# A change to a kernel

A Trainium2 kernel in raw Bass. Each change is traced through the code before it is run; then its result is given, and at the end why.

## The inputs

From the reference program:

~~~python
kernel_name = 'mk_seq_postln_d2_jaxref_r8_37ae21'
~~~

The reference program's inputs, by name, type and shape:

~~~text
L0_attn_x: float32 [4, 1024, 128]
L0_attn_t: float32 [512, 128]
L0_ffn_w_shared_in: float32 [128, 256]
L0_ffn_w_shared_out: float32 [128, 128]
L0_ffn_w1_shared: float32 [128, 256]
L0_ffn_w2: float32 [8, 128, 128]
L0_ffn_w_gate: float32 [128, 8]
L0_ffn_gate_bias: float32 [8]
L1_attn_phazor: float32 [128, 2]
L1_attn_phazor_init: float32 [128, 2]
L1_attn_last_conv_re: float32 [128]
L1_attn_last_conv_im: float32 [128]
L1_ffn_w_shared_in: float32 [128, 256]
L1_ffn_w_shared_out: float32 [128, 128]
L1_ffn_w1_shared: float32 [128, 256]
L1_ffn_w2: float32 [8, 128, 128]
L1_ffn_w_gate: float32 [128, 8]
L1_ffn_gate_bias: float32 [8]
~~~

## The kernel

This version passes the check below. Parts that the changes do not touch are left out, as marked.

~~~python
import numpy as np
import concourse.bass as bass
from concourse import mybir
from contextlib import ExitStack
F32 = mybir.dt.float32
ALU = mybir.AluOpType
ACT = mybir.ActivationFunctionType
AX = mybir.AxisListType
ADD, SUB, MUL = ALU.add, ALU.subtract, ALU.mult
P = 128
BATCH, TIME = 4, 1024
TAPS = 512
CHUNKS = TIME // P
WIDE = BATCH * P
HALF = WIDE // 2
GROUP = 512
TILES = GROUP // P
EXPERTS = 8
HALF_EXPERTS = EXPERTS // 2
EPS = 1e-5
FFT = 1536
BLOCKS = 6
ORDER = [3, 1, 5, 2, 4, 0]
ROOT = float(np.sqrt(3.0) / 2)
ROOT_P = float(1.0 / np.sqrt(P))
GROUPS = 2 * BATCH
UNITS = 2 * GROUPS
ROUTES = 2 * BATCH
NT = 2 * TILES
LAST = UNITS - 1
PARTS = 2
PART_TILES = TILES // PARTS
LOGITS = NT * EXPERTS
STRIP = 32
STRIPS = P // STRIP
STRIP_TOKENS = NT * P // STRIPS
DOUBLINGS = 10
SMALL_TABLES = 3
# ... lines 39 to 67 left out
def constants():
    return {
# ... lines 70 to 73 left out
        "rank": np.tile(np.arange(EXPERTS, 0, -1, dtype=np.float32), (P, 1, 1)),
    }
FWD = ["d06", "d24", "s15", "H", "re3", "V3", "d15", "A", "D", "B", "C", "re1", "re5", "V1", "V5",
       "E", "F", "G", "Em", "Ep", "Fm", "Fp", "V2", "V4", "re2", "re4", "k0", "k6"]
T_DVE = ["delta", "re3", "V3", "A", "C", "re1", "re5", "V1", "V5", "Em", "Ep", "Fm", "Fp", "re2", "re4",
         "k0", "k6"]
INV = ["a", "rm", "cc", "sm", "aR", "t2", "r", "g", "v", "uu", "p", "m", "gv", "s", "um",
       "e", "o", "ep", "t1", "q", "y3", "y0", "y6", "f", "qr", "qm", "w", "y1", "y5", "y7", "y2", "y4"]
U_READY = {1: "V1", 5: "V5", 3: "V3", 2: "re2", 4: "re4", 0: "k6"}
ROUTES_OF = [(0, 1), (2,), (3,), (4,), (5,), (6,), (7,)]
ROUTE_OF = {batch: r for r, batches in enumerate(ROUTES_OF) for batch in batches}
GATE_STEPS = 16
def gate_steps(r):
    return GATE_STEPS * r + (2 if r else 0)
PAIRS = [(0, 6), (2, 2), (1, 4), (3, 4)]
T_READY = {1: "V1", 5: "V5", 3: "V3", 2: "re2", 4: "re4", 0: "k6"}
def after(steps, name):
    return steps.index(name) + 1
TURNS = [(kind, half, i) for half in range(2) for kind in "fi" for i in range(BLOCKS)]
ROUTE_SLOT = {1: 1, 3: 2, 5: 3, 7: 4, 9: 5, 11: 6}
TURN_SLOT = {1: (4, 5), 2: (6, 7)}
# ... lines 95 to 104 left out
CH_TURN = {key: i for i, key in enumerate(channel_turns())}
def build(nc, d, out):
    ctx = ExitStack()
    with ctx:
        def sb(name, shape, dt=F32):
            return ctx.enter_context(nc.sbuf_tensor(name, shape, dt))
        def sem(name):
            return ctx.enter_context(nc.semaphore(name))
        xy = sb("xy", [P, CHUNKS, WIDE])
        y_all = xy[:].rearrange("p n (b c) -> p n b c", b=BATCH)
        def home(n, first=0, count=TILES):
            at = n % 2 * TILES + first
            return y_all[:, at:at + count, n % GROUPS // 2, :]
        first = sb("first", [P, 10240])
        second = sb("second", [P, 12288])
        third = sb("third", [P, 8704])
        def blocks(ap, n, size):
            return [ap[:, i * size:(i + 1) * size] for i in range(n)]
# ... lines 123 to 154 left out
        xT = [sb(f"xT{k}", [P, GROUP]) for k in range(GROUPS)]
        shifted, expo, key, pick = (sb(n, [P, 2 * NT, EXPERTS]) for n in ("shifted", "expo", "key", "pick"))
        gate = sb("gate", [P, 4, EXPERTS, TILES])
        gateT = [sb(f"gateT{i}", [4 * EXPERTS * TILES, P]) for i in range(2)]
        peak, total, rtotal, top, peak2, top2 = (sb(n, [P, 2 * NT]) for n in ("peak", "total", "rtotal", "top", "peak2", "top2"))
        junk = [xT[4 + e // 3][:, e % 3 * P:(e % 3 + 1) * P] for e in range(1 + EXPERTS)]
        ssq, ve, rs = ([sb(f"{n}{i}", [P, TILES]) for i in range(2)] for n in ("ssq", "ve", "rs"))
        ssq3, ve3, rs3 = ([sb(f"{n}{i}", [P, TILES]) for i in range(2)] for n in ("ssq3_", "ve3_", "rs3_"))
        stats1, sums1 = sb("stats1", [P, BATCH * NT, 6]), sb("sums1", [P, BATCH * NT, 2])
        nm1, dm1, qm1, se1, ve1, rs1, sh1 = (sb(n, [P, BATCH, NT])
                                             for n in ("nm1_", "dm1_", "qm1_", "se1_", "ve1_", "rs1_", "sh1_"))
        eps = sb("eps", [P, NT])
        half_neg, half_pos = sb("half_neg", [P, NT]), sb("half_pos", [P, 1])
        euler = sb("euler", [P, 1])
        phazor, phazor_init, last = sb("phazor", [P, 2]), sb("phazor_init", [P, 2]), sb("last", [P, 2])
# ... lines 170 to 174 left out
        ps = [ctx.enter_context(nc.psum_tensor(f"ps{i}", [P, GROUP], F32)) for i in range(8)]
# ... lines 176 to 183 left out
        def r_logit(r):
            return r_turned[r].rearrange("p (h j s) -> p j h s", h=2, j=STRIPS)[:, :, :, 0:EXPERTS]
        r_key, r_rest = route_ps[:, 0:2 * LOGITS], route_ps[:, 2 * LOGITS:4 * LOGITS]
        r_gateT = route_ps[:, 4 * LOGITS:4 * LOGITS + P]
        gates = nc.dram_tensor("gates", (ROUTES, 2 * EXPERTS * TILES, P), F32).ap()
# ... lines 189 to 197 left out
        products, spectra, z_block, z_kept = sem("products"), sem("spectra"), sem("z_block"), sem("z_kept")
        dve_inv = [sem(f"dve_inv{h}") for h in range(2)]
        pool_col, pool_tab, act_tab = sem("pool_col"), sem("pool_tab"), sem("act_tab")
        dve_ln1, pool_ln1, normed1 = sem("dve_ln1"), sem("pool_ln1"), sem("normed1")
        mean_found, centred = sem("mean_found"), sem("centred")
        ch_ready, ch_copied = sem("ch_ready"), sem("ch_copied")
# ... lines 204 to 217 left out
        T_KEPT = 2 * (BLOCKS - 1) + 1
        def spectra_after(half, i):
            return 2 * ((BLOCKS - 1) * half + i + 1)
        def x_turn(n):
            return CH_TURN[(1, n) if n < GROUPS else (3, n - GROUPS)] + 1
        LN1_STEPS = NT + 6
        SMALL_STEPS = 2 + 4 * (DOUBLINGS - 1) + 6 * SMALL_TABLES
        TABLE_STEPS = 2 * (DOUBLINGS - SMALL_TABLES) + 2
        block = ctx.enter_context(nc.Block())
        @block.sync
        def _(sp):
# ... lines 229 to 249 left out
            def write_gates(r):
                sp.wait_ge(gate_copied, r + 1)
                batches = ROUTES_OF[r]
                target = gates[batches[0]:batches[-1] + 1].rearrange("r a c -> (r a) c")
                sp.dma_start(target, gateT[r % 2][0:len(batches) * NT * EXPERTS]).then_inc(gate_written[r % 2], 16)
            def spread_part(n, r, g, part):
                first_row = (2 * g + part) * HALF_EXPERTS * TILES
# ... lines 257 to 293 left out
        def _(pe):
# ... lines 295 to 309 left out
            def bank_free(turn):
# ... lines 311 to 318 left out
                else:
                    pe.wait_ge(z_kept, 2 * (6 * half + i + 1))
            def transform_block(turn):
                kind, half, i = TURNS[turn]
                k = ORDER[i]
                bank_free(turn)
                if kind == "f":
                    pe.wait_ge(fwd_step[half], after(FWD, U_READY[k]))
                    matrix, source, done = fwd, u[half][k], x_block
                else:
                    if k:
                        pe.wait_ge(spectra, spectra_after(half, i))
                    else:
                        pe.wait_ge(products, 2 * (6 * half + i + 1))
                    matrix, source, done = inv, spec[half][k], z_block
                for o in range(2):
                    target = turn_ps[turn][:, o * HALF:(o + 1) * HALF]
                    if k == 0 and kind == "f":
                        last_ = mm(target, fwd[:, 0, 2 * o, :], source[o], start=True, stop=True)
                        continue
                    for q in range(2):
                        rows = prod[i % 2][q][:, o * HALF:(o + 1) * HALF] if k == 0 else source[q]
                        last_ = mm(target, matrix[:, k, 2 * o + q, :], rows, start=(q == 0), stop=(q == 1))
                last_.then_inc(done, 1)
            def channels(norm, k):
                turn = CH_TURN[(norm, k)]
                if norm == 1:
                    pe.wait_ge(normed1, k + 1)
                elif norm == 2:
                    pe.wait_ge(normed, k + 1)
                else:
                    pe.wait_ge(normed3, k + 1)
                if turn:
                    pe.wait_ge(ch_copied, turn)
                for t in range(TILES):
                    last_ = nc.tensor.transpose(to_ch[:, t * P:(t + 1) * P], home(k, t, 1).rearrange("p t c -> p (t c)"), ident[:])
                last_.then_inc(ch_ready, 1)
            def tokens3(m):
# ... lines 357 to 362 left out
                last_.then_inc(z_ready, 1)
            def logits(r):
                l = r // BATCH
                pe.wait_ge(ch_copied, x_turn(2 * r + 1))
                if r == 1:
                    pe.wait_ge(logits_kept, 1)
                elif r:
                    pe.wait_ge(gate_copied, ROUTE_OF[r])
                for j in range(STRIPS):
                    x = xT[2 * (r % BATCH) + j // 2]
                    last_ = mm(r_strips[STRIP * j:STRIP * (j + 1)], w_gate[l][:],
                               x[:, j % 2 * STRIP_TOKENS:(j % 2 + 1) * STRIP_TOKENS], start=True, stop=True)
                last_.then_inc(logits_done, 1)
            def turn_logits(r):
                pe.wait_ge(logits_kept, r + 1)
                for h in range(2):
                    last_ = nc.tensor.transpose(r_turned[r][:, h * P:(h + 1) * P], logit_rows[:, h * P:(h + 1) * P], ident[:])
                last_.then_inc(logits_turned, 1)
            def turn_gates(r):
                rows = len(ROUTES_OF[r]) * NT * EXPERTS
                pe.wait_ge(dve_gate, gate_steps(r + 1))
                nc.tensor.transpose(r_gateT[0:rows], gate[:].rearrange("p g e t -> p (g e t)")[:, 0:rows], ident[:]).then_inc(
                    gate_turned, 1)
            def hidden_shared(n):
                l, x = n // GROUPS, xT[n % GROUPS]
                pe.wait_ge(ch_copied, x_turn(n))
                if n == 0:
                    pe.wait_ge(z_kept, 12)
                else:
                    pe.wait_ge(silu_done, 2 * n)
                mm(gate_ps[:], w_sin[l][:, 0:P], x[:], start=True, stop=True).then_inc(gate_done, 1)
                if n:
                    pe.wait_ge(h_done, 2 * n - 1)
                mm(shared_ps[:], w_sin[l][:, P:2 * P], x[:], start=True, stop=True).then_inc(up_done, 1)
            def hidden_routed(n):
                l, x = n // GROUPS, xT[n % GROUPS]
                pe.wait_ge(silu_done, 2 * n + 1)
                mm(gate_ps[:], w_rin[l][:, 0:P], x[:], start=True, stop=True).then_inc(gate_done, 1)
                if n == 0:
                    pe.wait_ge(dve_gate, 4)
                if n == 1:
                    pe.wait_ge(h_done, 2)
                if n >= 2:
                    pe.wait_ge(scaled, EXPERTS * n)
                mm(routed_ps[:], w_rin[l][:, P:2 * P], x[:], start=True, stop=True).then_inc(up_done, 1)
            def tile_rows(target, n, t):
                l, at = n // GROUPS, slice(t * P, (t + 1) * P)
                mm(target[:, at], h_shared[n % 2][:, at], w_out[l][:, 0], start=True, stop=False)
                for e in range(EXPERTS):
                    if t == 0:
                        pe.wait_ge(scaled, EXPERTS * n + e + 1)
                    last_ = mm(target[:, at], hs[(EXPERTS * n + e) % 16][:, at], w_out[l][:, 1 + e], start=False,
                               stop=(e == EXPERTS - 1))
                return last_
            def experts(n, between):
                l = n // GROUPS
                pe.wait_ge(centred, (l + 1) * (1 + EXPERTS))
                if n >= 2:
                    pe.wait_ge(normed, n - 1)
                if n == 1:
                    pe.wait_ge(z_kept, 24)
                pe.wait_ge(h_done, 2 * n + 1)
                for t in range(TILES):
                    last_ = tile_rows(y_ps[n % 2], n, t)
                    if t == TILES - 1:
                        last_.then_inc(y_ready, 1)
                    for act_between in between.get(t, ()):
                        act_between()
            def last_experts():
                pe.wait_ge(normed, LAST - 1)
                pe.wait_ge(normed3, GROUPS)
                pe.wait_ge(h_done, 2 * LAST + 1)
                for part in range(PARTS):
                    for t in range(part * PART_TILES, (part + 1) * PART_TILES):
                        last_ = tile_rows(last_y[part], LAST, t)
                    last_.then_inc(y_ready, 1)
            def slot(n):
                if 2 <= n + 1 < UNITS:
                    hidden_shared(n + 1)
                if 0 <= n - 2 < GROUPS:
                    channels(2, n - 2)
                if n - 1 in ROUTE_SLOT:
                    turn_logits(ROUTES_OF[ROUTE_SLOT[n - 1]][0])
                if 2 <= n + 1 < UNITS:
                    hidden_routed(n + 1)
                if 0 <= n - 4 < GROUPS:
                    channels(3, n - 4)
                between = {t: [] for t in range(TILES)}
                if 0 <= n - 3 < GROUPS:
                    between[0].append(lambda: tokens3(n - 3))
                if n - 1 in ROUTE_SLOT:
                    between[1].append(lambda: turn_gates(ROUTE_SLOT[n - 1]))
                if n in TURN_SLOT:
                    between[2].append(lambda: channels(1, TURN_SLOT[n][0]))
                    between[3].append(lambda: channels(1, TURN_SLOT[n][1]))
                if n in ROUTE_SLOT:
                    between[3].append(lambda: logits(ROUTES_OF[ROUTE_SLOT[n]][0]))
                if n == LAST:
                    last_experts()
                else:
                    experts(n, between)
            def keep_running(count):
                for _ in range(count):
                    mm(to_ch[:, 0:HALF], idle_rows[:, 0:P], idle_rows, start=True, stop=True)
            pe.wait_ge(rows_set, 1)
            keep_running(8)
            pe.wait_ge(fwd_loaded[0], 16)
            filter_block(0)
            filter_block(1)
            pe.wait_ge(fwd_loaded[1], 16)
            filter_block(2)
            for turn in range(3):
                transform_block(turn)
            filter_block(3)
            pe.wait_ge(fwd_loaded[2], 16)
            filter_block(4)
            filter_block(5)
            for turn in range(3, 6):
                transform_block(turn)
            pe.wait_ge(inv_loaded, 16)
            for turn in range(6, 13):
                transform_block(turn)
            pe.wait_ge(const_loaded, 16 * 3)
            pe.wait_ge(weights_loaded[0], 16 * (5 + STRIPS))
            channels(1, 0)
            transform_block(13)
            channels(1, 1)
            transform_block(14)
            channels(1, 2)
            logits(0)
            channels(1, 3)
            turn_logits(0)
            logits(1)
            hidden_shared(0)
            turn_logits(1)
            transform_block(15)
            transform_block(16)
            hidden_routed(0)
            transform_block(17)
            turn_gates(0)
            transform_block(18)
            hidden_shared(1)
            transform_block(19)
            hidden_routed(1)
            for turn in range(20, 24):
                transform_block(turn)
            pe.wait_ge(weights_loaded[1], 16 * (5 + STRIPS))
            for n in range(UNITS):
                slot(n)
        @block.scalar
        def _(act):
            run = nc.scalar.activation
            act.dma_start(fwd[:, 1:4:2], d["fwd"][:, 1:4:2]).then_inc(fwd_loaded[0], 16)
            for b in (1, 3):
                for i, (n, step) in enumerate(PAIRS):
                    act.dma_start(y_all[:, n:n + step + 1:step, b], x_dram[:, n:n + step + 1:step, b]).then_inc(
                        x_loaded[b // 2][i], 16)
            act.dma_start(ident[:], d["ident"]).then_inc(const_loaded, 16)
            act.dma_start(centre[:], d["centre"]).then_inc(const_loaded, 16)
            act.dma_start(rank[:], d["rank"]).then_inc(const_loaded, 16)
            def keep_filter(i):
                k = ORDER[i]
                act.wait_ge(t_block, i + 1)
                if k == 0:
                    run(t_spec[:, 0:4], t_ps[i % 2][:].rearrange("p (a c) -> p a c", a=4), ACT.Copy).then_inc(t_kept, 1)
                    return
                at = 3 * k + 1
                run(t_spec[:, at:at + 2], t_ps[i % 2][:, 0:2 * P].rearrange("p (a c) -> p a c", a=2), ACT.Copy).then_inc(t_kept, 1)
                run(t_spec[:, at + 2], t_ps[i % 2][:, 0:P], ACT.Copy).then_inc(t_kept, 1)
            def keep_inverse(turn):
                _, half, i = TURNS[turn]
                act.wait_ge(z_block, 6 * half + i + 1)
                for o in range(2):
                    run(u[half][ORDER[i]][o], turn_ps[turn][:, o * HALF:(o + 1) * HALF], ACT.Copy).then_inc(z_kept, 1)
            def centre_weights(l):
                act.wait_ge(weights_loaded[l], 16 * (5 + STRIPS))
                for e in range(1 + EXPERTS):
                    run(junk[e], w_out[l][:, e], ACT.Copy, scale=-1.0 / P, accum_out=w_mean[l][:, e:e + 1]).then_inc(mean_found, 1)
                for e in range(1 + EXPERTS):
                    act.wait_ge(mean_found, l * (1 + EXPERTS) + e + 1)
                    run(w_out[l][:, e], w_out[l][:, e], ACT.Identity, bias=w_mean[l][:, e:e + 1]).then_inc(centred, 1)
            def normalise1(k):
                b, g = k // 2, k % 2
                act.wait_ge(pool_ln1, (b + 1) * 2)
                for t in range(TILES):
                    chunk = g * TILES + t
                    last_ = run(y_all[:, chunk, b, :], y_all[:, chunk, b, :], ACT.Identity,
                                bias=sh1[:, b, chunk:chunk + 1], scale=rs1[:, b, chunk:chunk + 1])
                last_.then_inc(normed1, 1)
            def copy_channels(norm, k):
                turn = CH_TURN[(norm, k)]
                act.wait_ge(ch_ready, turn + 1)
                if norm == 2:
                    if k >= 4:
                        act.wait_ge(driven, 2 * (k - 3))
                    target = x2T[k % 4]
                else:
                    if norm == 1 and k == GROUPS - 1:
                        act.wait_ge(scaled, EXPERTS)
                    target = xT[k][:]
                run(target, to_ch[:], ACT.Copy).then_inc(ch_copied, 1)
            def silu(n, kind):
                act.wait_ge(gate_done, 2 * n + kind + 1)
                if n:
                    act.wait_ge(h_done, 2 * n + kind - 1)
                run(sil[kind], gate_ps[:], ACT.Silu).then_inc(silu_done, 1)
            def keep_logits(r):
                act.wait_ge(logits_done, r + 1)
                if r == 1:
                    act.wait_ge(logits_turned, 1)
                run(logit_rows[:], r_strips, ACT.Identity, bias=bias[r // BATCH][:]).then_inc(logits_kept, 1)
            def exponentials(r):
                count = len(ROUTES_OF[r])
                act.wait_ge(dve_gate, gate_steps(r) + 2 * count)
                run(expo[:, 0:count * NT], shifted[:, 0:count * NT], ACT.Exp).then_inc(exp_done, 1)
            def copy_gates(r):
                act.wait_ge(gate_turned, r + 1)
                if r >= 2:
                    act.wait_ge(gate_written[r % 2], 16 * (r // 2))
                rows = len(ROUTES_OF[r]) * NT * EXPERTS
                run(gateT[r % 2][0:rows], r_gateT[0:rows], ACT.Copy).then_inc(gate_copied, 1)
            def tile(n, t):
                return home(n, t, 1).rearrange("p t c -> p (t c)")
            def squares(n):
                act.wait_ge(summed, n + 1)
                if n >= 2:
                    act.wait_ge(pool_ve, n - 1)
                for t in range(TILES):
                    last_ = run(tile(n, t), y_ps[n % 2][:, t * P:(t + 1) * P], ACT.Square, scale=ROOT_P,
                                accum_out=ssq[n % 2][:, t:t + 1])
# ... lines 593 to 605 left out
                last_.then_inc(squared, 1)
            def last_normalise(part):
                act.wait_ge(pool_rs, LAST + part + 1)
                for t in range(part * PART_TILES, (part + 1) * PART_TILES):
                    last_ = run(tile(LAST, t), last_y[part][:, t * P:(t + 1) * P], ACT.Copy, scale=rs[LAST % 2][:, t:t + 1])
                last_.then_inc(normed, 1)
            def squares3(m):
                act.wait_ge(z_added, m + 1)
                if m >= 2:
                    act.wait_ge(pool_ve3, m - 1)
                for t in range(TILES):
                    last_ = run(tile(m, t), to_tok3[:, t * P:(t + 1) * P], ACT.Square, scale=ROOT_P,
                                accum_out=ssq3[m % 2][:, t:t + 1])
                last_.then_inc(squared3, 1)
            def normalise3(m):
                act.wait_ge(pool_rs3, m + 1)
                for t in range(TILES):
                    last_ = run(tile(m, t), to_tok3[:, t * P:(t + 1) * P], ACT.Copy, scale=rs3[m % 2][:, t:t + 1])
                last_.then_inc(normed3, 1)
            def table_products(j):
                n, im = 1 << j, powers[:, j, 1:2]
                act.wait_ge(pool_tab, SMALL_STEPS)
                if j > SMALL_TABLES:
                    act.wait_ge(dve_tab, 2 * (j - SMALL_TABLES))
                run(cosT[:, n:2 * n], sinT[:, 0:n], ACT.Copy, scale=im).then_inc(act_tab, 1)
                run(sinT[:, n:2 * n], cosT[:, 0:n], ACT.Copy, scale=im).then_inc(act_tab, 1)
            def factor_products():
                act.wait_ge(dve_tab, TABLE_STEPS - 2)
                run(in_re, sinT[:], ACT.Copy, scale=phazor_init[:, 1:2]).then_inc(act_tab, 1)
                run(in_im, sinT[:], ACT.Copy, scale=phazor_init[:, 0:1]).then_inc(act_tab, 1)
            def slot(n):
                if n - 1 in ROUTE_SLOT:
                    keep_logits(ROUTES_OF[ROUTE_SLOT[n - 1]][0])
                if 2 <= n + 1 < UNITS:
                    silu(n + 1, 0)
                if 0 <= n - 2 < GROUPS:
                    copy_channels(2, n - 2)
                if 2 <= n + 1 < UNITS:
                    silu(n + 1, 1)
                if n - 1 in ROUTE_SLOT:
                    exponentials(ROUTE_SLOT[n - 1])
                if 0 <= n - 4 < GROUPS:
                    copy_channels(3, n - 4)
                if n:
                    squares(n - 1)
                if n == 1:
                    table_products(9)
                if n in TURN_SLOT:
                    normalise1(TURN_SLOT[n][0])
                if n:
                    normalise(n - 1)
                if n - 1 in ROUTE_SLOT:
                    copy_gates(ROUTE_SLOT[n - 1])
                if n == 1:
                    factor_products()
                if n in TURN_SLOT:
                    copy_channels(1, TURN_SLOT[n][0])
                    normalise1(TURN_SLOT[n][1])
                if 0 <= n - 3 < GROUPS:
                    squares3(n - 3)
                if n in TURN_SLOT:
                    copy_channels(1, TURN_SLOT[n][1])
                if 0 <= n - 3 < GROUPS:
                    normalise3(n - 3)
            for i in range(BLOCKS):
                keep_filter(i)
            centre_weights(0)
            for turn in range(6, 12):
                keep_inverse(turn)
            centre_weights(1)
            normalise1(0)
            normalise1(1)
            copy_channels(1, 0)
            normalise1(2)
            copy_channels(1, 1)
            normalise1(3)
            copy_channels(1, 2)
            keep_logits(0)
            copy_channels(1, 3)
            keep_logits(1)
            table_products(3)
            exponentials(0)
            silu(0, 0)
            silu(0, 1)
            copy_gates(0)
            table_products(4)
            keep_inverse(18)
            silu(1, 0)
            keep_inverse(19)
            table_products(5)
            silu(1, 1)
            keep_inverse(20)
            table_products(6)
            keep_inverse(21)
            table_products(7)
            keep_inverse(22)
            keep_inverse(23)
            table_products(8)
            for n in range(UNITS):
                slot(n)
            for part in range(PARTS):
                last_squares(part)
            for part in range(PARTS):
                last_normalise(part)
        @block.gpsimd
        def _(pool):
            tt, ts_ = nc.gpsimd.tensor_tensor, nc.gpsimd.tensor_scalar
            pool.dma_start(phazor[:], d["L1_attn_phazor"]).then_inc(param_loaded, 16)
            pool.dma_start(phazor_init[:], d["L1_attn_phazor_init"]).then_inc(param_loaded, 16)
            pool.dma_start(last[:, 0:1], d["L1_attn_last_conv_re"].rearrange("(p o) -> p o", o=1)).then_inc(param_loaded, 16)
            pool.dma_start(last[:, 1:2], d["L1_attn_last_conv_im"].rearrange("(p o) -> p o", o=1)).then_inc(param_loaded, 16)
            for l in range(2):
                nc.gpsimd.memset(w_gate[l][:], 0.0).then_inc(padded, 1)
                nc.gpsimd.memset(bias[l][:], 0.0).then_inc(padded, 1)
            nc.gpsimd.memset(half_neg[:], -0.5).then_inc(set_up, 1)
            nc.gpsimd.memset(eps[:], EPS).then_inc(set_up, 1)
            nc.gpsimd.memset(half_pos[:], 0.5).then_inc(set_up, 1)
            nc.gpsimd.memset(euler[:], float(np.e)).then_inc(set_up, 1)
            nc.gpsimd.memset(cosT[:, 0:1], 1.0).then_inc(pool_tab, 1)
            nc.gpsimd.memset(sinT[:, 0:1], 0.0).then_inc(pool_tab, 1)
            zr, zi = powers[:, :, 0], powers[:, :, 1]
            def decay():
                pool.wait_ge(param_loaded, 16 * 4)
                pool.wait_ge(set_up, 4)
                tt(col[:, 0:2], phazor[:], phazor[:], MUL).then_inc(pool_col, 1)
                pool.wait_ge(pool_col, 1)
                tt(col[:, 2:3], col[:, 0:1], col[:, 1:2], ADD).then_inc(pool_col, 1)
                pool.wait_ge(pool_col, 2)
                tt(col[:, 3:4], col[:, 2:3], half_pos[:, 0:1], ALU.pow).then_inc(pool_col, 1)
                tt(col[:, 4:5], col[:, 2:3], half_neg[:, 0:1], ALU.pow).then_inc(pool_col, 1)
                pool.wait_ge(pool_col, 4)
                ts_(powers[:, 0, 0:2], phazor[:], col[:, 4:5], None, MUL).then_inc(pool_col, 1)
                ts_(col[:, 5:6], col[:, 3:4], -1.0, None, MUL).then_inc(pool_col, 1)
                pool.wait_ge(pool_col, 6)
                tt(col[:, 6:7], euler[:, 0:1], col[:, 5:6], ALU.pow).then_inc(pool_col, 1)
                pool.wait_ge(pool_col, 7)
            def square_power(j):
                pool.wait_ge(pool_tab, 2 + 4 * j)
                re, im = zr[:, j:j + 1], zi[:, j:j + 1]
                tt(powers[:, j, 2:3], re, re, MUL).then_inc(pool_tab, 1)
                tt(powers[:, j, 3:4], im, im, MUL).then_inc(pool_tab, 1)
                ts_(powers[:, j + 1, 1:2], re, im, 2.0, MUL, MUL).then_inc(pool_tab, 1)
                pool.wait_ge(pool_tab, 2 + 4 * j + 3)
                tt(zr[:, j + 1:j + 2], powers[:, j, 2:3], powers[:, j, 3:4], SUB).then_inc(pool_tab, 1)
            def small_table(j):
                n, re, im = 1 << j, zr[:, j:j + 1], zi[:, j:j + 1]
                done = 2 + 4 * (DOUBLINGS - 1) + 6 * j
                pool.wait_ge(pool_tab, done)
                ts_(cosT[:, n:2 * n], cosT[:, 0:n], re, None, MUL).then_inc(pool_tab, 1)
                ts_(small_tmp[:, 0:n], sinT[:, 0:n], im, None, MUL).then_inc(pool_tab, 1)
                ts_(sinT[:, n:2 * n], cosT[:, 0:n], im, None, MUL).then_inc(pool_tab, 1)
                ts_(small_tmp[:, 8:8 + n], sinT[:, 0:n], re, None, MUL).then_inc(pool_tab, 1)
                pool.wait_ge(pool_tab, done + 4)
                tt(cosT[:, n:2 * n], cosT[:, n:2 * n], small_tmp[:, 0:n], SUB).then_inc(pool_tab, 1)
                tt(sinT[:, n:2 * n], sinT[:, n:2 * n], small_tmp[:, 8:8 + n], ADD).then_inc(pool_tab, 1)
            def first_state():
                re, im = zr[:, 0:1], zi[:, 0:1]
                tt(col[:, 8:9], last[:, 1:2], im, MUL).then_inc(pool_col, 1)
                tt(col[:, 9:10], last[:, 1:2], re, MUL).then_inc(pool_col, 1)
                tt(col[:, 12:13], last[:, 0:1], re, MUL).then_inc(pool_col, 1)
                tt(col[:, 13:14], last[:, 0:1], im, MUL).then_inc(pool_col, 1)
                pool.wait_ge(pool_col, 11)
                tt(col[:, 10:11], col[:, 12:13], col[:, 8:9], SUB).then_inc(pool_col, 1)
                tt(col[:, 11:12], col[:, 13:14], col[:, 9:10], ADD).then_inc(pool_col, 1)
            def product_sums(half, i):
                k, turn = ORDER[i], 6 * half + i
                pool.wait_ge(products, 2 * (turn + 1))
                p0, p1 = prod[turn % 2]
                tt(spec[half][k][0], p0[:, 0:HALF], p0[:, HALF:2 * HALF], SUB).then_inc(spectra, 1)
                tt(spec[half][k][1], p1[:, 0:HALF], p1[:, HALF:2 * HALF], ADD).then_inc(spectra, 1)
            def scale_shift1(b):
                pool.wait_ge(dve_ln1, (b + 1) * LN1_STEPS)
                tt(rs1[:, b], ve1[:, b], half_neg[:], ALU.pow).then_inc(pool_ln1, 1)
                pool.wait_ge(pool_ln1, b * 2 + 1)
                tt(sh1[:, b], nm1[:, b], rs1[:, b], MUL).then_inc(pool_ln1, 1)
            def root(n):
                pool.wait_ge(squared, n + 1)
                tt(ve[n % 2][:], ssq[n % 2][:], eps[:, 0:TILES], ADD).then_inc(pool_ve, 1)
                pool.wait_ge(pool_ve, n + 1)
                if n >= 2:
                    pool.wait_ge(normed, n - 1)
                tt(rs[n % 2][:], ve[n % 2][:], half_neg[:, 0:TILES], ALU.pow).then_inc(pool_rs, 1)
# ... lines 788 to 820 left out
            def slot(n):
                if n in (1, 2):
                    scale_shift1(n + 1)
                if n:
                    root(n - 1)
                if 0 <= n - 2 < GROUPS:
                    drive_state(n - 2)
                if 0 <= n - 3 < GROUPS:
                    root3(n - 3)
                if 0 <= n - 2 < GROUPS:
                    turn_state(n - 2)
# ... lines 832 to 853 left out
        def _(dve):
            tt, ts_, stt = nc.vector.tensor_tensor, nc.vector.tensor_scalar, nc.vector.scalar_tensor_tensor
            def filter_sums(piece):
                t = [t_in[:, n, :] for n in range(4)]
                A, C, Em, Ep = (t_w[:, i, :] for i in range(4))
                U = [[t_u[:, k, i, :] for i in range(2)] for k in range(BLOCKS)]
# ... lines 860 to 874 left out
                if piece == 2:
# ... lines 876 to 883 left out
                    tt(U[0][1], Em, U[4][1], SUB).then_inc(dve_t, 1)
            def forward_transform(half, piece):
                step = fwd_step[half]
                D, E, Em, Ep, Fm, Fp, d06, d24, s15, d15, A, B, F, G, H, C = work[half]
                x = [xy[:, n, half * HALF:(half + 1) * HALF] for n in range(CHUNKS)]
                v = u[half]
                def have(pair):
                    dve.wait_ge(x_loaded[half][pair], 16 * 2)
                def own(name):
                    dve.wait_ge(step, after(FWD, name))
                if piece == 0:
                    have(0)
                    tt(d06, x[0], x[6], SUB).then_inc(step, 1)
                    have(1)
                    tt(d24, x[2], x[4], SUB).then_inc(step, 1)
                    have(2)
                    tt(s15, x[1], x[5], ADD).then_inc(step, 1)
                    have(3)
                    own("s15")
                    tt(H, s15, x[7], SUB).then_inc(step, 1)
                    tt(v[3][0], d06, d24, SUB).then_inc(step, 1)
                    own("H")
                    tt(v[3][1], H, x[3], SUB).then_inc(step, 1)
                if piece == 1:
                    tt(d15, x[1], x[5], SUB).then_inc(step, 1)
                    stt(A, d24, 0.5, d06, MUL, ADD).then_inc(step, 1)
                    tt(D, x[2], x[4], ADD).then_inc(step, 1)
                    own("A")
                    tt(B, d15, x[7], SUB).then_inc(step, 1)
                    stt(C, H, 0.5, x[3], MUL, ADD).then_inc(step, 1)
                    own("B")
                    stt(v[1][0], B, ROOT, A, MUL, ADD).then_inc(step, 1)
                    stt(v[5][0], B, -ROOT, A, MUL, ADD).then_inc(step, 1)
                    own("C")
                    stt(v[1][1], D, ROOT, C, MUL, ADD).then_inc(step, 1)
                    stt(v[5][1], D, -ROOT, C, MUL, ADD).then_inc(step, 1)
                if piece == 2:
                    tt(E, x[0], x[6], ADD).then_inc(step, 1)
                    tt(F, s15, x[7], ADD).then_inc(step, 1)
                    tt(G, d15, x[7], ADD).then_inc(step, 1)
                    own("F")
                    tt(Em, E, x[3], SUB).then_inc(step, 1)
                    tt(Ep, E, x[3], ADD).then_inc(step, 1)
                    tt(Fm, F, D, SUB).then_inc(step, 1)
                    tt(Fp, F, D, ADD).then_inc(step, 1)
                if piece == 3:
                    own("G")
                    tt(v[2][1], G, d24, ADD).then_inc(step, 1)
                    tt(v[4][1], G, d24, SUB).then_inc(step, 1)
                    own("Fp")
                    stt(v[2][0], Fm, 0.5, Em, MUL, ADD).then_inc(step, 1)
                    stt(v[4][0], Fp, -0.5, Ep, MUL, ADD).then_inc(step, 1)
                    tt(v[0][0], Ep, Fp, ADD).then_inc(step, 1)
                    tt(v[0][1], Em, Fm, SUB).then_inc(step, 1)
            def multiply_spectra(half, i):
                k, turn = ORDER[i], 6 * half + i
                bank = turn_ps[TURNS.index(("f", half, i))]
                if half == 0:
                    dve.wait_ge(t_kept, 2 * (i + 1) if k else T_KEPT)
                dve.wait_ge(x_block, turn + 1)
                if turn == BLOCKS + 1:
                    dve.wait_ge(z_block, BLOCKS)
                elif turn >= 2:
                    dve.wait_ge(spectra, spectra_after((turn - 2) // BLOCKS, (turn - 2) % BLOCKS))
                x = bank[:].rearrange("p (o b c) -> p o b c", o=2, b=2)
                for which in range(2):
                    at = 3 * k + 1 + which if k else 2 * which
                    t = t_spec[:, at:at + 2, :].unsqueeze(2).to_broadcast([P, 2, 2, P])
                    tt(prod[turn % 2][which].rearrange("p (o b c) -> p o b c", o=2, b=2), x, t, MUL).then_inc(products, 1)
            def inverse_transform(half, part):
                (R0, R6), (R1, S1), (R2, S2), (R3, S3), (R4, S4), (R5, S5) = u[half]
                a, rm, cc, sm, t2, r, g_, p, v, uu, gv, m, s_, um, aR, e = work[half]
                o, q, t1, ep, f, w = a, cc, rm, uu, g_, v
                qr, qm = a, rm
                y = [xy[:, n, half * HALF:(half + 1) * HALF] for n in range(CHUNKS)]
                kept, step = 12 * half, dve_inv[half]
                def own(name):
                    dve.wait_ge(step, after(INV, name))
                if part == 0:
                    dve.wait_ge(z_kept, kept + 6)
                    tt(a, R1, R5, ADD).then_inc(step, 1)
                    tt(rm, R1, R5, SUB).then_inc(step, 1)
                    tt(cc, S1, S5, ADD).then_inc(step, 1)
                    tt(sm, S1, S5, SUB).then_inc(step, 1)
                    own("cc")
                    tt(aR, a, R3, ADD).then_inc(step, 1)
                    tt(t2, cc, S3, SUB).then_inc(step, 1)
                    stt(r, cc, 0.5, S3, MUL, ADD).then_inc(step, 1)
                    stt(g_, a, 0.5, R3, MUL, SUB).then_inc(step, 1)
                    dve.wait_ge(z_kept, kept + 10)
                    tt(v, S2, S4, SUB).then_inc(step, 1)
                    tt(uu, S2, S4, ADD).then_inc(step, 1)
                    tt(p, R2, R4, ADD).then_inc(step, 1)
                    tt(m, R2, R4, SUB).then_inc(step, 1)
                    own("uu")
                    tt(gv, g_, v, ADD).then_inc(step, 1)
                    stt(s_, rm, ROOT, uu, MUL, ADD).then_inc(step, 1)
                    stt(um, rm, -ROOT, uu, MUL, ADD).then_inc(step, 1)
                if part == 1:
                    dve.wait_ge(z_kept, kept + 12)
                    own("um")
                    tt(e, R0, R6, ADD).then_inc(step, 1)
                    tt(o, R0, R6, SUB).then_inc(step, 1)
                    own("e")
                    tt(ep, e, p, ADD).then_inc(step, 1)
                    own("o")
                    tt(t1, o, m, SUB).then_inc(step, 1)
                    stt(q, m, 0.5, o, MUL, ADD).then_inc(step, 1)
                    own("t1")
                    tt(y[3], t1, t2, ADD).then_inc(step, 1)
                    tt(y[0], ep, aR, ADD).then_inc(step, 1)
                    tt(y[6], ep, aR, SUB).then_inc(step, 1)
                    stt(f, p, -0.5, e, MUL, ADD).then_inc(step, 1)
                if part == 2:
                    own("y3")
                    tt(qr, q, r, ADD).then_inc(step, 1)
                    tt(qm, q, r, SUB).then_inc(step, 1)
                    own("f")
                    stt(w, sm, ROOT, f, MUL, ADD).then_inc(step, 1)
                    own("qm")
                    tt(y[1], qr, s_, ADD).then_inc(step, 1)
                    tt(y[5], qr, s_, SUB).then_inc(step, 1)
                    tt(y[7], qm, um, ADD).then_inc(step, 1)
                    own("w")
                    tt(y[2], w, gv, ADD).then_inc(step, 1)
                    tt(y[4], w, gv, SUB).then_inc(step, 1)
            def moments1(b):
                stats, sums = stats1[:, b * NT:(b + 1) * NT], sums1[:, b * NT:(b + 1) * NT]
                dve.wait_ge(dve_inv[b // 2], len(INV))
                for n in range(NT):
                    nc.vector.bn_stats(stats[:, n, :], y_all[:, n, b, :]).then_inc(dve_ln1, 1)
                even, odd = stats[:, :, 1:3], stats[:, :, 4:6]
                done = b * LN1_STEPS + NT
                dve.wait_ge(dve_ln1, done)
                tt(sums, even, odd, ADD).then_inc(dve_ln1, 1)
                tt(dm1[:, b], even[:, :, 0], odd[:, :, 0], SUB).then_inc(dve_ln1, 1)
                dve.wait_ge(dve_ln1, done + 1)
                ts_(nm1[:, b], sums[:, :, 0], -0.5, None, MUL).then_inc(dve_ln1, 1)
                dve.wait_ge(dve_ln1, done + 2)
                stt(qm1[:, b], dm1[:, b], 0.25, dm1[:, b], MUL, MUL).then_inc(dve_ln1, 1)
                ts_(se1[:, b], sums[:, :, 1], 1.0 / P, EPS, MUL, ADD).then_inc(dve_ln1, 1)
                dve.wait_ge(dve_ln1, done + 5)
                tt(ve1[:, b], se1[:, b], qm1[:, b], ADD).then_inc(dve_ln1, 1)
            def best(target, source):
                nc.vector.tensor_reduce(target, source, AX.X, ALU.max).then_inc(dve_gate, 1)
            def route_first(r):
                batches = ROUTES_OF[r]
                done, count = gate_steps(r), len(batches) * NT
                def own(n):
                    dve.wait_ge(dve_gate, done + n)
                def all_(tile):
                    return tile[:, 0:count]
                def over_experts(ap):
                    return ap.unsqueeze(2).to_broadcast([P, count, EXPERTS])
                def strips(ap):
                    return ap.rearrange("p (j h) -> p j h", h=2)
                key_ = r_key.rearrange("p (a e) -> p a e", e=EXPERTS)[:, 0:count]
                dve.wait_ge(logits_turned, batches[-1] + 1)
                for i, b in enumerate(batches):
                    best(strips(peak[:, i * NT:(i + 1) * NT]), r_logit(b))
                own(len(batches))
                for i, b in enumerate(batches):
                    at = slice(i * NT, (i + 1) * NT)
                    tt(shifted[:, at].rearrange("p (j h) e -> p j h e", h=2), r_logit(b),
                       strips(peak[:, at]).unsqueeze(3).to_broadcast([P, STRIPS, 2, EXPERTS]), SUB).then_inc(dve_gate, 1)
                first_ = 2 * len(batches)
                own(first_)
                stt(key_, all_(shifted), 0.0, rank[:].to_broadcast([P, count, EXPERTS]), ALU.is_equal, MUL).then_inc(dve_gate, 1)
                own(first_ + 1)
                best(all_(top), key_)
                own(first_ + 2)
                tt(key_, key_, over_experts(all_(top)), ALU.is_equal).then_inc(dve_gate, 1)
            def route_second(r):
                batches = ROUTES_OF[r]
                done, count = gate_steps(r) + 2 * (len(batches) - 1), len(batches) * NT
                def own(n):
                    dve.wait_ge(dve_gate, done + n)
                def all_(tile):
                    return tile[:, 0:count]
                def over_experts(ap):
                    return ap.unsqueeze(2).to_broadcast([P, count, EXPERTS])
                key_, rest = (ap.rearrange("p (a e) -> p a e", e=EXPERTS)[:, 0:count] for ap in (r_key, r_rest))
                ranks = rank[:].to_broadcast([P, count, EXPERTS])
                dve.wait_ge(exp_done, r + 1)
                nc.vector.tensor_reduce(all_(total), all_(expo), AX.X, ADD).then_inc(dve_gate, 1)
                own(6)
                nc.vector.reciprocal(all_(rtotal), all_(total)).then_inc(dve_gate, 1)
                own(5)
                stt(rest, key_, -2.0, all_(expo), MUL, ADD).then_inc(dve_gate, 1)
                own(8)
                best(all_(peak2), rest)
                own(9)
                tt(all_(key), rest, over_experts(all_(peak2)), ALU.is_equal).then_inc(dve_gate, 1)
                own(10)
                tt(rest, ranks, all_(key), MUL).then_inc(dve_gate, 1)
                own(11)
                best(all_(top2), rest)
                own(12)
                tt(all_(pick), rest, over_experts(all_(top2)), ALU.is_equal).then_inc(dve_gate, 1)
                own(13)
                tt(key_, key_, all_(pick), ADD).then_inc(dve_gate, 1)
                own(14)
                tt(key_, key_, all_(expo), MUL).then_inc(dve_gate, 1)
                own(15)
                if r:
                    dve.wait_ge(gate_turned, r)
                groups = 2 * len(batches)
                tt(gate[:, 0:groups].rearrange("p g e t -> p g t e"), key_.rearrange("p (g t) e -> p g t e", t=TILES),
                   over_experts(all_(rtotal)).rearrange("p (g t) e -> p g t e", t=TILES), MUL).then_inc(dve_gate, 1)
            def hidden(n, kind):
                dve.wait_ge(up_done, 2 * n + kind + 1)
                dve.wait_ge(silu_done, 2 * n + kind + 1)
                if kind == 0:
                    target, up = h_shared[n % 2], shared_ps
                else:
                    target, up = (routed_ps if n else h_first)[:], routed_ps
                tt(target, up[:], sil[kind], MUL).then_inc(h_done, 1)
            def scale_rows(n, between):
                dve.wait_ge(h_done, 2 * n + 2)
                rows = routed_ps if n else h_first
                if n == 1:
                    dve.wait_ge(spectra, spectra_after(1, BLOCKS - 2))
                for e in range(EXPERTS):
                    if e % HALF_EXPERTS == 0:
                        dve.wait_ge(spread_done[n % 2][e // HALF_EXPERTS], 16 * (n // 2 + 1))
                    tt(hs[(EXPERTS * n + e) % 16], rows[:], wbc[n % 2][:, e], MUL).then_inc(scaled, 1)
                    if e in between:
                        between[e]()
            def tiles(ap):
                return ap.rearrange("p (t c) -> p t c", c=P)
            def add_input(n):
                dve.wait_ge(y_ready, n + 1)
                tt(tiles(y_ps[n % 2][:]), tiles(y_ps[n % 2][:]), home(n), ADD).then_inc(summed, 1)
            def last_input(part):
                y = tiles(last_y[part][:])[:, part * PART_TILES:(part + 1) * PART_TILES]
                dve.wait_ge(y_ready, LAST + part + 1)
                tt(y, y, home(LAST, part * PART_TILES, PART_TILES), ADD).then_inc(summed, 1)
            def add_tokens(m):
                dve.wait_ge(z_ready, m + 1)
                tt(tiles(to_tok3[:]), tiles(to_tok3[:]), home(m), ADD).then_inc(z_added, 1)
            def scan(m):
                lo, hi = m % 2 * GROUP, (m % 2 + 1) * GROUP
                dve.wait_ge(pool_col, 13)
                for part in range(2):
                    dve.wait_ge(driven, 2 * m + part + 1)
                    if m >= 2:
                        dve.wait_ge(turned, 2 * m - 3 + part)
                    if m % 2:
                        dve.wait_ge(scanned, 2 * m - 1 + part)
                    start = state[part][:, lo - 1:lo] if m % 2 else col[:, 10 + part:11 + part]
                    nc.vector.tensor_tensor_scan(state[part][:, lo:hi], col[:, 6:7].to_broadcast([P, GROUP]),
                                                 drive[part][m % 2], start, MUL, ADD).then_inc(scanned, 1)
            def table_sums(j):
                n, re, done = 1 << j, powers[:, j, 0:1], 2 * (j - SMALL_TABLES)
                dve.wait_ge(act_tab, done + 2)
                if done:
                    dve.wait_ge(dve_tab, done)
                stt(cosT[:, n:2 * n], cosT[:, 0:n], re, cosT[:, n:2 * n], MUL, SUB).then_inc(dve_tab, 1)
                stt(sinT[:, n:2 * n], sinT[:, 0:n], re, sinT[:, n:2 * n], MUL, ADD).then_inc(dve_tab, 1)
            def factor_sums():
                dve.wait_ge(act_tab, TABLE_STEPS)
                stt(in_re, cosT[:], phazor_init[:, 0:1], in_re, MUL, ADD).then_inc(dve_tab, 1)
                stt(in_im, cosT[:], phazor_init[:, 1:2], in_im, MUL, SUB).then_inc(dve_tab, 1)
            def slot(n):
                if n:
                    add_input(n - 1)
                if n == 1:
                    inverse_transform(1, 1)
                if n == 2:
                    moments1(3)
                if 2 <= n + 1 < UNITS:
                    hidden(n + 1, 0)
                if n - 1 in ROUTE_SLOT:
                    route_first(ROUTE_SLOT[n - 1])
                if 2 <= n + 1 < UNITS:
                    hidden(n + 1, 1)
                if n - 1 in ROUTE_SLOT:
                    route_second(ROUTE_SLOT[n - 1])
                between = {}
                if n == 1:
                    inverse_transform(1, 2)
                    moments1(2)
                    between[0] = lambda: table_sums(8)
                    between[4] = lambda: table_sums(9)
                if 0 <= n - 3 < GROUPS:
                    between[2 if n - 1 in ROUTE_SLOT else 7] = lambda: add_tokens(n - 3)
                if 2 <= n + 1 < UNITS:
                    scale_rows(n + 1, between)
                if n == 1:
                    factor_sums()
                if 0 <= n - 2 < GROUPS:
                    scan(n - 2)
            nc.vector.memset(idle_rows, 0.0).then_inc(rows_set, 1)
            filter_sums(0)
            filter_sums(1)
            forward_transform(0, 0)
            forward_transform(0, 1)
            filter_sums(2)
            forward_transform(0, 2)
            multiply_spectra(0, 0)
            forward_transform(0, 3)
            for i in range(1, 6):
                multiply_spectra(0, i)
            forward_transform(1, 0)
            for part in range(3):
                inverse_transform(0, part)
            moments1(0)
            moments1(1)
            multiply_spectra(1, 0)
            forward_transform(1, 1)
            multiply_spectra(1, 1)
            multiply_spectra(1, 2)
            forward_transform(1, 2)
            forward_transform(1, 3)
            route_first(0)
            multiply_spectra(1, 3)
            route_second(0)
            hidden(0, 0)
            hidden(0, 1)
            table_sums(3)
            multiply_spectra(1, 4)
            multiply_spectra(1, 5)
            table_sums(4)
            hidden(1, 0)
            hidden(1, 1)
            table_sums(5)
            scale_rows(0, {})
            table_sums(6)
            scale_rows(1, {})
            table_sums(7)
            inverse_transform(1, 0)
            for n in range(UNITS):
                slot(n)
            for part in range(PARTS):
                last_input(part)
INPUTS = ["L0_attn_x", "L0_attn_t", "L0_ffn_w_shared_in", "L0_ffn_w_shared_out", "L0_ffn_w1_shared", "L0_ffn_w2",
          "L0_ffn_w_gate", "L0_ffn_gate_bias", "L1_attn_phazor", "L1_attn_phazor_init", "L1_attn_last_conv_re",
          "L1_attn_last_conv_im", "L1_ffn_w_shared_in", "L1_ffn_w_shared_out", "L1_ffn_w1_shared", "L1_ffn_w2",
          "L1_ffn_w_gate", "L1_ffn_gate_bias"]
def kernel(**inputs):
    import concourse.bacc as bacc
    from concourse.bass_utils import run_bass_kernel_spmd
    nc = bacc.Bacc("TRN2", target_bir_lowering=False, num_devices=1)
    arrays, aps = {}, {}
    for name, value in [(n, inputs[n]) for n in INPUTS] + list(constants().items()):
        a = np.ascontiguousarray(value)
        arrays[f"in_{name}"] = a
        aps[name] = nc.dram_tensor(f"in_{name}", a.shape, mybir.dt.from_np(a.dtype), kind="ExternalInput").ap()
    out = nc.dram_tensor("out_0", (BATCH, TIME, P), F32, kind="ExternalOutput").ap()
    build(nc, aps, out)
    r = run_bass_kernel_spmd(nc, [arrays], core_ids=[0])
    return r.results[0]["out_0"]
~~~

## The check

Each version is built for the chip and then run in the instruction-level simulator with its race detector on. The run must end, and the outputs must be finite and agree with the reference within bounds. A version can fail by a data race, a semaphore race, a deadlock, NaN or inf, wrong values, a read of memory that it has not written, or a refusal by the build. The simulator fills memory that was never written with NaN and refuses most reads of bytes that still belong to an earlier tile.

## Change 1, to the kernel above

~~~diff
--- before.py
+++ after.py
@@ -484,27 +484,34 @@
                 transform_block(turn)
             pe.wait_ge(const_loaded, 16 * 3)
             pe.wait_ge(weights_loaded[0], 16 * (5 + STRIPS))
+            for count in (16, 20, 24, 28, 32):
+                pe.wait_ge(dve_inv[0], count)
+                keep_running(3)
+            for count in (NT, LN1_STEPS, LN1_STEPS + NT):
+                pe.wait_ge(dve_ln1, count)
+                keep_running(3)
             channels(1, 0)
+            channels(1, 1)
             transform_block(13)
-            channels(1, 1)
+            logits(0)
+            channels(1, 2)
             transform_block(14)
-            channels(1, 2)
-            logits(0)
+            turn_logits(0)
             channels(1, 3)
-            turn_logits(0)
+            hidden_shared(0)
             logits(1)
-            hidden_shared(0)
+            transform_block(15)
             turn_logits(1)
-            transform_block(15)
             transform_block(16)
             hidden_routed(0)
             transform_block(17)
+            transform_block(18)
             turn_gates(0)
-            transform_block(18)
             hidden_shared(1)
             transform_block(19)
+            transform_block(20)
             hidden_routed(1)
-            for turn in range(20, 24):
+            for turn in range(21, 24):
                 transform_block(turn)
             pe.wait_ge(weights_loaded[1], 16 * (5 + STRIPS))
             for n in range(UNITS):
@@ -688,18 +695,18 @@
             silu(0, 0)
             silu(0, 1)
             copy_gates(0)
+            silu(1, 0)
+            keep_inverse(18)
             table_products(4)
-            keep_inverse(18)
-            silu(1, 0)
             keep_inverse(19)
-            table_products(5)
             silu(1, 1)
             keep_inverse(20)
+            table_products(5)
+            keep_inverse(21)
+            keep_inverse(22)
             table_products(6)
-            keep_inverse(21)
+            keep_inverse(23)
             table_products(7)
-            keep_inverse(22)
-            keep_inverse(23)
             table_products(8)
             for n in range(UNITS):
                 slot(n)
@@ -1191,27 +1198,27 @@
             moments1(1)
             multiply_spectra(1, 0)
             forward_transform(1, 1)
+            forward_transform(1, 2)
             multiply_spectra(1, 1)
+            forward_transform(1, 3)
             multiply_spectra(1, 2)
-            forward_transform(1, 2)
-            forward_transform(1, 3)
             route_first(0)
             multiply_spectra(1, 3)
             route_second(0)
+            multiply_spectra(1, 4)
             hidden(0, 0)
             hidden(0, 1)
+            multiply_spectra(1, 5)
             table_sums(3)
-            multiply_spectra(1, 4)
-            multiply_spectra(1, 5)
-            table_sums(4)
             hidden(1, 0)
             hidden(1, 1)
+            table_sums(4)
+            scale_rows(0, {})
             table_sums(5)
-            scale_rows(0, {})
+            inverse_transform(1, 0)
             table_sums(6)
             scale_rows(1, {})
             table_sums(7)
-            inverse_transform(1, 0)
             for n in range(UNITS):
                 slot(n)
             for part in range(PARTS):
~~~

### Trace

1. Hunks.
   - PE: adds `keep_running(3)` eight times, behind waits on `dve_inv[0]` (16 to 32) and `dve_ln1` (8, 14, 22). Each writes `to_ch[:, 0:HALF]` and reads `idle_rows`. It also reorders `channels(1, k)`, `logits`, `turn_logits`, `hidden_*`, `turn_gates` and turns 13 to 20.
   - ACT: reorders `silu(1, *)`, `keep_inverse(18..23)` and `table_products(4..7)`.
   - DVE: moves `forward_transform(1, 2)` and `(1, 3)` earlier, `multiply_spectra(1, 4)` before `hidden(0, 0)`, `table_sums(4)` and `(5)` later, and `inverse_transform(1, 0)` before `table_sums(6)`.

2. New wait values. Part 0 of INV ends at `um`, step 15. `e` is 16, `f` is 24 and `y4` is 32, so 32 is reachable. LN1_STEPS = 8+6 = 14, giving waits 8, 14 and 22. `moments1(1)` reaches 28. DVE issues all of this before `multiply_spectra(1, 0)`, and its inverse half 0 needs only turns 6 to 11, already issued by PE. No cycle. Both semaphores rise only from DVE.

3. Does `keep_running` overwrite a live bank? The first follows `dve_inv[0] >= 16`. Step 16 comes after `dve.wait_ge(z_kept, kept + 6)` and `dve.wait_ge(z_kept, kept + 12)`, so ACT has read every half-0 inverse bank, and DVE has finished half-0 products. Turn 12 is still live until `multiply_spectra(1, 0)`. Could it be in `to_ch`? The passing `channels(1, 0)` waits only `normed1`, which `dve_ln1 >= 14` can release while DVE is still in `moments1(1)`. It would already overwrite turn 12, so those banks differ. The later channels writes are on the same PE queue.

4. Is `idle_rows` still quiet then? It is zeroed before `rows_set`, but its placement lies in omitted lines. Its use without `[:]` suggests a view. Nothing printed names another writer; this stays a residual risk.

5. PE and ACT over channels. ACT runs copy(1,0), normalise1(2), copy(1,1), normalise1(3), copy(1,2), keep_logits(0), copy(1,3), keep_logits(1). `logits(0)` needs copies 0 and 1, both issued by PE beforehand, and reads only xT[0] and xT[1]. `turn_logits(0)` follows `channels(1, 2)`, so keep_logits(0) is reachable. `logits(1)` waits four copies and `logits_kept` 1; ACT's second keep waits `logits_turned` 1. `hidden_shared(0)` waits `z_kept` 12. These close.

6. DVE front part. Turn 13 needs V1 and turn 14 needs V5, both in piece 1. Pieces 1, 2, 3 keep their order, so the FWD counts hold. G reads d15, completed by `own("B")`; Em waits `own("F")`; V2 waits `own("G")`; re2 waits `own("Fp")`. `route_first(0)` needs `logits_turned` 2, behind turn 15, whose operand comes from piece 3. `bank_free` is partly omitted, but products through (1,2) precede routing.

7. Gates. Route 0 makes 7 + 11 = 18 increments, equal to `gate_steps(1)`. Before `turn_gates(0)`, PE runs turn 18, needing `spectra` 12 from product (1,0). `multiply_spectra(1, 4)` needs x_block 11, turn 16, which PE issues before `hidden_routed(0)`. (1,5) needs turn 17 and the Pool sums of (1,3). None waits on `copy_gates(0)`.

8. Second hidden unit. ACT's `silu(1, 0)` needs gate_done 3, from `hidden_shared(1)` ahead of turns 19 and 20, and h_done 1 from `hidden(0, 0)`. keep_inverse(18) follows. `table_products(4)` needs dve_tab 2: `table_sums(3)` precedes `hidden(1, 0)`. keep_inverse(19) follows, so a turn-20 bank wait on z_kept 14 or 16 resolves. `hidden_routed(1)` then releases `silu(1, 1)`, `hidden(1, 1)` and `table_sums(4)`, whose act_tab 4 is already done.

9. Tail. `table_products(5)` waits dve_tab 4, meeting `table_sums(4)`. `table_sums(5)` follows scale_rows(0) and needs act_tab 6, satisfied. `inverse_transform(1, 0)` needs z_kept 18 and 22, that is keep_inverse(20) and (22), both before `table_products(6)`. That one waits dve_tab 6 from `table_sums(5)`. `table_products(7)` waits dve_tab 8, after the inverse. Product 8 waits 10, after scale_rows(1). No loop.

10. Moved writes. `scale_rows(0)` now has only `table_sums(4)` behind `hidden(1, 1)`, but silu_done 4 implies ACT through keep_inverse(19) and PE through turn 20, at least as far along PE as before. Could hs[8..15] overlap work[1] or u[1]? In the passing order scale_rows(1) preceded the inverse while `experts(1)` read hs later; overlap with either would already lose data. `scale_rows(1)` keeps its `spectra` 20 wait.

11. Forecast: the version should pass. The riskiest access is the warm-up write to `to_ch`, which step 3 finds in a bank other than turn 12's. The unseen home of `idle_rows` and the unseen bank waits leave some doubt, a race being the likelier failure.

Verdict before the run: it passes the check (chance of passing: 80 in 100).

### Result

The version passed the check.

## Why change 1 passed

A near version deadlocked:

~~~text
DeadlockException: Deadlock detected!
simulate(): machine quiescent with 16 timeline(s) still parked — deadlock:
  Core 0: DVE waits for ACT, ACT waits for DVE.
  Core 0: DVE is stuck at I-2874 (TensorTensor, kernel.py:1107): silu_done (Sem158) is 3 and m
~~~

From that version to this one:

~~~diff
--- before.py
+++ after.py
@@ -696,16 +696,16 @@
             silu(0, 1)
             copy_gates(0)
+            silu(1, 0)
+            keep_inverse(18)
             table_products(4)
-            keep_inverse(18)
-            silu(1, 0)
             keep_inverse(19)
-            table_products(5)
             silu(1, 1)
             keep_inverse(20)
+            table_products(5)
+            keep_inverse(21)
+            keep_inverse(22)
             table_products(6)
-            keep_inverse(21)
+            keep_inverse(23)
             table_products(7)
-            keep_inverse(22)
-            keep_inverse(23)
             table_products(8)
             for n in range(UNITS):
~~~

The easiest place to break is the cycle between ACT and DVE over the table doublings. DVE now runs `hidden(1, 1)` before `table_sums(4)`. `hidden(1, 1)` waits `silu_done` 2·1+1+1 = 4, and `table_products(5)` waits `dve_tab` 2·(5−3) = 4, which only `table_sums(4)` supplies. So ACT must issue `silu(1, 1)` before `table_products(5)`; this version does.

The near version had `table_products(5)` ahead of `silu(1, 1)`. Three silus were done, ACT waited for `dve_tab` 4, and DVE waited for the fourth silu. The message gives this: DVE and ACT wait for each other, DVE at a TensorTensor with `silu_done` 3. It cuts off before the wanted value and names no ACT instruction; `hidden(1, 1)` and `table_products(5)` are the likely pair by the counts.

The later pairs hold too. `inverse_transform(1, 0)` needs `z_kept` 18 and 22, given by `keep_inverse(20)` and `keep_inverse(22)`, both ahead of `table_products(6)`. That product waits `dve_tab` 6 from `table_sums(5)`, which DVE issues before the inverse. The deciding rule comes from the code: each engine's stream blocks at its own `wait_ge`, so the two orders must agree.

On a chip. No chip run of this version is shown, and a pass in the simulator leaves that open.

The trace in hindsight. The forecast was right. Steps 8 and 9 decided it: they put `silu(1, 1)` and `hidden(1, 1)` ahead of `table_sums(4)`, then matched `table_products(5)` at `dve_tab` 4. Recounted, these values hold, as do 7 + 11 = 18 for the gates, 15, 16, 24 and 32 in INV, and 14 and 28 for `dve_ln1`. 

Step 3's separation of `to_ch` from turn 12 and step 10's on `hs` overlap lean on the earlier kernel having passed. Step 4 leaves the placement of `idle_rows` open, and steps 6 and 8 guess at `bank_free`. The pass settles these doubts for the checker only. Step 11 ranks the warm-up write as riskiest, while the near version broke in the ACT and DVE order.

To carry over. When two engines' programs are reordered and each waits on the other's counters, list both new orders side by side. Check that every increment a wait needs is issued ahead of any instruction that itself depends on that wait.
